# A change to a kernel

A Trainium2 kernel in Tile. Each change is traced through the code before it is run; then its result is given, and at the end why.

## The inputs

From the reference program:

~~~python
kernel_name = 'mk_prb_d1_jaxref_r4_55c6e7'
~~~

The reference program's inputs, by name, type and shape:

~~~text
L0_attn_hidden_states: float32 [4, 2048, 256]
L0_attn_Wq: float32 [256, 256]
L0_attn_Wk: float32 [256, 256]
L0_attn_Wv: float32 [256, 256]
L0_attn_conv_q: float32 [256, 4]
L0_attn_conv_k: float32 [256, 4]
L0_attn_conv_v: float32 [256, 4]
L0_attn_W_init: float32 [1, 16, 16, 16]
L0_attn_ln_gamma: float32 [16]
L0_attn_ln_beta: float32 [16]
L0_attn_Wg: float32 [256, 256]
L0_attn_Wo: float32 [256, 256]
L0_ffn_Wr: float32 [256, 16]
L0_ffn_br: float32 [16]
L0_ffn_W1: float32 [16, 256, 256]
L0_ffn_b1: float32 [16, 256]
L0_ffn_g1: float32 [16, 256]
L0_ffn_be1: float32 [16, 256]
L0_ffn_W2: float32 [16, 256, 256]
L0_ffn_b2: float32 [16, 256]
~~~

## The kernel

This version passes the check below. Parts that the changes do not touch are left out, as marked.

~~~python
from contextlib import ExitStack
import concourse.bass as bass
import concourse.tile as tile
from concourse import mybir
from concourse.masks import make_identity
from concourse._compat import with_exitstack
FP = mybir.dt.float32
I32 = mybir.dt.int32
AF = mybir.ActivationFunctionType
ALU = mybir.AluOpType
AX = mybir.AxisListType
PSUM = bass.MemoryType.PSUM
DRAM = bass.MemoryType.DRAM
PE = mybir.EngineType.PE
DVE = mybir.EngineType.DVE
P = 128
LN_EPS = 1e-5
L2_EPS = 1e-12
@with_exitstack
def titans_moe_kernel(
    ctx: ExitStack,
    tc: tile.TileContext,
# ... lines 23 to 25 left out
):
    nc = tc.nc
    B, L, D = x.shape
    N = B * L
    H = W_init.shape[1]
    DK = W_init.shape[2]
    E = Wr.shape[1]
    KS = conv_q.shape[1]
    HALO = KS - 1
    BLK = 512
    NB = N // BLK
    BPB = L // BLK
    NC = BLK // P
    NTT = N // P
    HH = H // 2
    NS = (2 * N + E * (P - 1)) // P
    xf = x.rearrange("b l d -> (b l) d")
    of = out.rearrange("b l d -> (b l) d")
    SPLIT = 12
    LANES = 3
    const = ctx.enter_context(tc.tile_pool(name="const", bufs=1))
    keep = ctx.enter_context(tc.tile_pool(name="keep", bufs=1))
    stp = ctx.enter_context(tc.tile_pool(name="stp", bufs=2))
    dram = ctx.enter_context(tc.tile_pool(name="dram", bufs=1, space=DRAM))
    pmm = ctx.enter_context(tc.tile_pool(name="pmm", bufs=6, space=PSUM))
    po = ctx.enter_context(tc.tile_pool(name="po", bufs=1, space=PSUM))
    pst = ctx.enter_context(tc.tile_pool(name="pst", bufs=1, space=PSUM))
    def bank():
        return pmm.tile([P, BLK], FP, name="mm")
    RW = D + 1
    xn_d = dram.tile([N, D], FP, name="xn_d")
    NQ = -(-NS // LANES)
    xs_d = dram.tile([P * NQ * LANES, RW], FP, name="xs_d")
    y_d = dram.tile([2 * N + LANES * P, D], FP, name="y_d")
    res_d = dram.tile([SPLIT * BLK, D], FP, name="res_d")
    XB = 2 * BLK
    LATE = (NB - SPLIT) * XB
    SCR = NB * XB
    WSZ = E * 2 * D
    BIG = max(LATE + 2 * WSZ + E * D, SCR + 10 * XB)
    big = keep.tile([P, BIG], FP, name="big")
    SCRN = BIG - SCR
    assert SPLIT % BPB == 0
    scr = big[:, SCR:]
    TAIL = SCRN - 4 * BLK
    osq, sqq = (
        scr[:, TAIL + z * 2 * BLK : TAIL + (z + 1) * 2 * BLK].rearrange(
            "p (o t) -> p o t", o=2
        )
        for z in range(2)
    )
    def at(off, n):
        return big[:, off : off + n]
    def block_at(i):
        return (i - SPLIT) * XB if i >= SPLIT else LATE + i * XB
    xnT = [at(block_at(i), XB).rearrange("p (a t) -> p a t", a=2) for i in range(NB)]
    w1 = at(LATE, WSZ).rearrange("p (e k) -> p e k", e=E)
    w2 = at(LATE + WSZ, WSZ).rearrange("p (e k) -> p e k", e=E)
    b1b = at(LATE + 2 * WSZ, E * D).rearrange("p (e k) -> p e k", e=E)
    def load_w(w, src, j, n, eng):
        es = slice(j * n, (j + 1) * n)
        eng.dma_start(
            out=w[:, es, :].rearrange("p e (a o) -> p e a o", a=2),
            in_=src[es].rearrange("e (a p) o -> p e a o", p=P),
        )
    def load_b1(j):
        es = bass.ts(j, E // 2)
        nc.sync.dma_start(
            out=b1b[:, es, :].rearrange("p e o -> p (e o)"),
            in_=b1[es].rearrange("e o -> (e o)").partition_broadcast(P),
        )
    ident = const.tile([P, P], FP, name="ident")
    make_identity(nc, ident)
    nhalf = const.tile([P, NC], FP, name="nhalf")
    nc.gpsimd.memset(nhalf, -0.5)
    row_i = const.tile([P, NTT, 2], I32, name="row_i")
    nc.gpsimd.iota(row_i, pattern=[[2 * P, NTT], [1, 2]], base=0, channel_multiplier=2)
    pos_i = const.tile([P, 2, NTT], I32, name="pos_i")
    wts = const.tile([P, 2, NTT], FP, name="wts")
    et_i = const.tile([1, NS], I32, name="et_i")
    g1T = const.tile([P, E, 4], FP, name="g1T")
    wr = const.tile([P, 2, E], FP, name="wr")
    brT = const.tile([E, 1], FP, name="brT")
    wT = {}
    def load_weight(n, w, eng):
        j = len(wT)
        wl = at(block_at(NB - 1 - j // 2) + j % 2 * 2 * D, 2 * D).rearrange(
            "p (o i) -> p o i", o=2
        )
        wT[n] = const.tile([P, 2, D], FP, name=f"w{n}T")
        eng.dma_start(out=wl, in_=w.rearrange("(o p) i -> p o i", p=P))
        return wl
    def turn_weight(n, wl):
        pw = bank()
        for a in range(2):
            for o in range(2):
                nc.tensor.transpose(
                    pw[:, a * D + o * P : a * D + (o + 1) * P],
                    wl[:, o, bass.ts(a, P)], ident,
                )
        nc.scalar.copy(wT[n].rearrange("p a o -> p (a o)"), pw)
    cw = {n: const.tile([P, 2, KS], FP, name=f"c{n}") for n in "kqv"}
    bd = const.tile([P, P], FP, name="bd")
    nc.gpsimd.memset(bd, 1.0)
    bd3 = bd.rearrange("p (h d) -> p h d", d=DK)
    nc.gpsimd.affine_select(
        out=bd3, in_=bd3, pattern=[[-DK, HH], [0, DK]], compare_op=ALU.is_ge,
        fill=0.0, base=0, channel_multiplier=1,
    )
    nc.gpsimd.affine_select(
        out=bd3, in_=bd3, pattern=[[DK, HH], [0, DK]], compare_op=ALU.is_ge,
        fill=0.0, base=DK - 1, channel_multiplier=-1,
    )
    cz = const.tile([P, P], FP, name="cz")
    nc.gpsimd.memset(cz, 1.0)
    nc.gpsimd.affine_select(
        out=cz, in_=cz, pattern=[[1, P]], compare_op=ALU.is_ge,
        fill=0.0, base=0, channel_multiplier=-1,
    )
    ex = const.tile([P, NC, 2, P], FP, name="ex")
    exf = ex.rearrange("p c o q -> p (c o q)")
    nc.gpsimd.memset(exf, 1.0)
    ex3 = exf.rearrange("p (c h d) -> p c h d", c=NC, d=DK)
    nc.gpsimd.affine_select(
        out=ex3, in_=ex3, pattern=[[-32, NC], [-1, H], [0, DK]],
        compare_op=ALU.is_equal, fill=0.0, base=0, channel_multiplier=1,
    )
    tiny = const.tile([P, 1], FP, name="tiny")
    nc.gpsimd.memset(tiny, LN_EPS * L2_EPS)
    tiny2 = const.tile([P, 1], FP, name="tiny2")
    nc.gpsimd.memset(tiny2, L2_EPS)
    s0c = const.tile([P, 2, DK], FP, name="s0c")
    s0 = const.tile([P, 2, P], FP, name="s0")
    gb = const.tile([P, 2], FP, name="gb")
    def load_small():
        for n, w in (("k", conv_k), ("v", conv_v), ("q", conv_q)):
            nc.scalar.dma_start(out=cw[n], in_=w.rearrange("(a p) j -> p a j", p=P))
        nc.scalar.dma_start(
            out=s0c, in_=W_init[0].rearrange("(o h) k v -> (h k) o v", o=2)
        )
        for j, w in enumerate((ln_gamma, ln_beta)):
            for h in range(HH):
                nc.sync.dma_start(
                    out=gb[bass.ts(h, DK), j : j + 1],
                    in_=w.rearrange("(d o) -> d o", o=1),
                )
    hm = const.tile([P, HH], FP, name="hm")
    par = const.tile([P, 2], FP, name="par")
    cen = const.tile([P, P], FP, name="cen")
    hv = const.tile([P, 2, 2, 32], FP, name="hv")
    nc.gpsimd.memset(hv, 0.0)
    NVZ = 2
    vzs = [const.tile([P, 2 * H * 32], FP, name=f"vz{r}") for r in range(NVZ)]
    for t in vzs:
        nc.gpsimd.memset(t, 0.0)
    halo = {n: const.tile([P, 2, HALO], FP, name=f"halo_{n}") for n in "kqv"}
    none = const.tile([P, 4], FP, name="none")
    nc.gpsimd.memset(none, 0.0)
    czb = cz.unsqueeze(1).to_broadcast([P, 4, P])
    bdb = bd.unsqueeze(1).to_broadcast([P, 2, P])
    def more_constants():
        for n in "kqv":
            nc.vector.tensor_scalar(
                cw[n][:, :, KS - 1], cw[n][:, :, KS - 1], 1.0, None, ALU.add
            )
        nc.vector.tensor_copy(hm, bd3[:, :, 0])
        nc.vector.tensor_reduce(par, hm.rearrange("p (r j) -> p j r", j=2), AX.X, ALU.add)
        nc.vector.scalar_tensor_tensor(cen, bd, -1.0 / DK, ident, ALU.mult, ALU.add)
        for o in range(2):
            for z, f in enumerate((1.0 / DK, LN_EPS)):
                nc.vector.tensor_scalar(
                    hv[:, z, o, bass.ts(o, HH)], hm, f, None, ALU.mult
                )
        s0m = const.tile([P, 2], FP, name="s0m")
        nc.vector.tensor_reduce(s0m, s0c, AX.X, ALU.add)
        nc.vector.scalar_tensor_tensor(
            s0c, s0m.unsqueeze(2).to_broadcast([P, 2, DK]), -1.0 / DK, s0c,
            ALU.mult, ALU.add,
        )
        for o in range(2):
            nc.vector.tensor_tensor(
                s0[:, o, :].rearrange("p (h d) -> p h d", d=DK), bd3,
                s0c[:, o, :].unsqueeze(1).to_broadcast([P, HH, DK]), ALU.mult,
            )
    TE = NTT * E
    logit = scr[:, 0:TE].rearrange("p (t e) -> p t e", e=E)
    XT = NC * D
    assert TE + 4 * XT + 2 * BLK <= SCRN
    def ln_load(i):
        o_ = TE + (i % 2) * 2 * XT
        xt = scr[:, o_ : o_ + XT].rearrange("p (c d) -> p c d", c=NC)
        nc.sync.dma_start(
            out=xt, in_=xf[bass.ts(i, BLK), :].rearrange("(c p) d -> p c d", p=P)
        )
    def ln(i, sp):
        rows = bass.ts(i, BLK)
        o_ = TE + (i % 2) * 2 * XT
        xt = scr[:, o_ : o_ + XT].rearrange("p (c d) -> p c d", c=NC)
        xn = scr[:, o_ + XT : o_ + 2 * XT].rearrange("p (c d) -> p c d", c=NC)
        o_ = TE + 4 * XT + (i % 2) * BLK
        lgT = scr[0:E, o_ : o_ + BLK]
        st = sp.tile([P, NC, 6], FP, name="st")
        mv = sp.tile([P, NC, 2], FP, name="mv")
        for c in range(NC):
            nc.vector.bn_stats(st[:, c, :], xt[:, c, :])
            nc.vector.bn_aggr(mv[:, c, :], st[:, c, :])
        ve = sp.tile([P, NC], FP, name="ve")
        nc.vector.tensor_scalar(ve, mv[:, :, 1], LN_EPS, None, ALU.add)
        rs = sp.tile([P, NC], FP, name="rs")
        nc.gpsimd.tensor_tensor(rs, ve, nhalf, ALU.pow)
        mr = sp.tile([P, NC], FP, name="mr")
        nc.vector.scalar_tensor_tensor(mr, mv[:, :, 0], -1.0, rs, ALU.mult, ALU.mult)
        for c in range(NC):
            nc.scalar.activation(
# ... lines 240 to 242 left out
        nc.scalar.dma_start(
            out=xn_d[rows, :].rearrange("(c p) d -> p c d", p=P), in_=xn
        )
        if i + 2 < NB:
# ... lines 247 to 260 left out
        pt = bank()
# ... lines 262 to 269 left out
    def routing(qp):
        room = {"at": TE, "end": 7 * TE}
        def take(n):
            o_ = room["at"]
            room["at"] += n
            assert room["at"] <= room["end"]
            return scr[:, o_ : o_ + n]
        def big_():
            return take(TE).rearrange("p (t e) -> p t e", e=E)
# ... lines 279 to 281 left out
        def small():
            return take(NTT)
        def over_e(t):
            return t.unsqueeze(2).to_broadcast([P, NTT, E])
# ... lines 286 to 307 left out
        )
        def first_max(src, k):
            m = small()
            nc.vector.tensor_reduce(m, src, AX.X, ALU.max)
# ... lines 312 to 337 left out
        yield
        def scan(src, n, mk):
            cur, s, r = src, 1, 0
            while s < n:
                nxt = mk(r)
                nc.vector.tensor_copy(nxt[:, 0:s], cur[:, 0:s])
                nc.vector.tensor_tensor(
                    nxt[:, s:n], cur[:, s:n], cur[:, 0 : n - s], ALU.add
                )
                yield
                cur, s, r = nxt, 2 * s, r + 1
            return cur
# ... lines 350 to 395 left out
        sm = small()
# ... lines 397 to 419 left out
        yield
    def name(ins):
        return ins.ins if isinstance(ins, bass.BassInstruction) else ins
    def wait_for(ins, others):
        for o in others:
            tc.add_manual_dep(
                name(ins), o.name,
                mybir.DependencyInfo(
                    mybir.DependencyClass.Sync, mybir.DependencyReason.DATA
                ),
                reason="rows of several scatters",
            )
    def scatter_rows(done, dst, index, src):
        ins = nc.gpsimd.indirect_dma_start(
            out=dst[:, :],
# ... lines 435 to 439 left out
        ins = name(ins)
# ... lines 441 to 443 left out
        if len(done) >= LANES:
            wait_for(ins, done[-LANES:][:1])
        done.append(ins)
    xs_done, y_done = [], []
    NXT = 7
# ... lines 449 to 454 left out
    def load_rows(g):
        t = xt2[g % NXT]
        nc.sync.dma_start(
            out=t[:, :, 0:D],
            in_=xn_d[bass.ts(g, P), :].unsqueeze(1).to_broadcast([P, 2, D]),
        )
# ... lines 461 to 475 left out
    def empty_row():
        nc.gpsimd.memset(empty, 0.0)
        nc.gpsimd.iota(
            empty[:, :, D : D + 1].bitcast(I32), pattern=[[P, LANES], [1, 1]],
            base=2 * N, channel_multiplier=1,
        )
    A = {}
    G = {}
    state = {}
    todo = {"ln": 2, "route": None, "scatter": None}
    def tick():
        if todo["scatter"] is not None:
            if next(todo["scatter"], "end") == "end":
                todo["scatter"] = None
    def tick_behind(ins):
        if todo["scatter"] is not None:
            n = len(xs_done)
            tick()
            if len(xs_done) > n:
                wait_for(xs_done[-1], [name(ins)])
    def over_d(t, n):
        return t.unsqueeze(2).to_broadcast([P, n, DK])
    def values(t):
        return t.rearrange("p (a s d) -> p a s d", s=4, d=DK)[:, :, 0:4:3, :]
    def project(i, n, bp):
        a_ = A.setdefault(i, {})
        zT = bp.tile([P, 2, BLK], FP, name=f"{n}T", bufs=1 if n == "v" else 2)
        a_[n] = zT
        for o in range(2):
            pp = bank()
            for a in range(2):
                nc.tensor.matmul(
                    pp, wT[n][:, a, bass.ts(o, P)], xnT[i][:, a, :],
                    start=(a == 0), stop=(a == 1),
                )
            raw = bp.tile([P, HALO + BLK], FP, name="raw")
            nc.scalar.copy(
                raw[:, 0:HALO], halo[n][:, o, :] if i % BPB > 0 else none[:, 0:HALO]
            )
            nc.scalar.copy(raw[:, HALO:], pp)
            if i % BPB < BPB - 1:
                nc.scalar.copy(halo[n][:, o, :], pp[:, BLK - HALO :])
            acc = bp.tile([P, BLK], FP, name="acc")
            nc.scalar.activation(
                acc, pp, AF.Copy, scale=cw[n][:, o, KS - 1 : KS]
            )
            for j in range(KS - 1):
                nc.vector.scalar_tensor_tensor(
                    acc, raw[:, j : j + BLK], cw[n][:, o, j : j + 1], acc,
                    ALU.mult, ALU.add,
                )
            nc.scalar.activation(zT[:, o, :], acc, AF.Silu)
            tick()
    def keys(i, bp):
        a_ = A[i]
        kt = bp.tile([P, NC, D], FP, name="kt")
        ss = bp.tile([P, NC, H], FP, name="ss", bufs=1)
        for u in range(2):
            pt = bank()
            for c in range(2):
                for o in range(2):
                    nc.tensor.transpose(
                        pt[:, c * D + o * P : c * D + (o + 1) * P],
                        a_["k"][:, o, bass.ts(2 * u + c, P)], ident,
                    )
            nc.scalar.copy(kt[:, 2 * u : 2 * u + 2, :].rearrange("p c d -> p (c d)"), pt)
            sq = bp.tile([P, BLK], FP, name="sqk", bufs=1)
            nc.scalar.activation(sq, pt, AF.Square)
            nc.vector.tensor_reduce(
                ss[:, 2 * u : 2 * u + 2, :].rearrange("p c h -> p (c h)"),
                sq.rearrange("p (h d) -> p h d", d=DK), AX.X, ALU.add,
            )
        a_["kt"], a_["ss"] = kt, ss
    def keys_root(i, bp):
        ss = A[i]["ss"]
        nc.scalar.activation(ss, ss, AF.Sqrt, bias=tiny2)
    def keys_rest(i, bp):
        rn = bp.tile([P, NC, H], FP, name="rn")
        nc.vector.reciprocal(rn, A[i]["ss"])
        A[i]["rn"] = rn
    def vals(i, u):
        a_ = A[i]
        a_.setdefault("vz", [])
        pt = bank()
        for c in range(2):
            for o in range(2):
                nc.tensor.matmul(
                    pt[:, c * D + o * P : c * D + (o + 1) * P],
                    a_["v"][:, o, bass.ts(2 * u + c, P)], cen,
                    start=True, stop=True,
                )
        vz = vzs[(2 * i + u) % NVZ]
        rn = a_["rn"][:, 2 * u : 2 * u + 2, :].rearrange("p c h -> p (c h)")
        nc.vector.tensor_tensor(
            values(vz),
            pt.rearrange("p (a s d) -> p a s d", s=2, d=DK),
            over_d(rn, 2 * H).rearrange("p (a s) d -> p a s d", s=2),
            ALU.mult,
        )
        for c in range(2):
            a_["vz"].append(vz[:, c * H * 32 : (c + 1) * H * 32])
    def mask_q(g, cp):
        i, c = divmod(g, NC)
        qm = cp.tile([P, 2, 2, P], FP, name="qm")
        ins = nc.gpsimd.tensor_tensor(
            qm, A[i]["q"][:, :, bass.ts(c, P)].unsqueeze(2).to_broadcast([P, 2, 2, P]),
            par.unsqueeze(1).unsqueeze(3).to_broadcast([P, 2, 2, P]), ALU.mult,
        )
        if todo["scatter"] is not None:
            tc.keep_in_program_order(ins)
        A[i].setdefault("qm", {})[c] = qm
        if c % 2 == 0:
            tick()
    def scores(g, cp):
        i, c = divmod(g, NC)
        a_, cols = A[i], bass.ts(c, P)
        qm = a_["qm"].pop(c)
        ps = [bank() for r in range(4)]
        for o in range(2):
            for r in range(4):
                rows = bass.ts(r, 32)
                nc.tensor.matmul(
                    ps[r][:, bass.ts(o, 2 * P)], a_["k"][rows, o, cols], qm[rows, o, :, :],
                    start=True, stop=True,
                )
        sm = []
        for r in range(4):
            s = cp.tile([P, 2, 2, P], FP, name="sm", bufs=8)
            ins = nc.vector.tensor_tensor(
                s.rearrange("p o j q -> p (o j) q"),
                ps[r].rearrange("p (z q) -> p z q", q=P), czb, ALU.mult,
            )
            sm.append(s)
            if r % 2 == 0:
                tick_behind(ins)
        G[g] = sm
    def mix(g, bp, cp):
        i, c = divmod(g, NC)
        a_, cols, sm = A[i], bass.ts(c, P), G.pop(g)
        in_seq = g % (BPB * NC)
        vz = a_["vz"][c]
        if in_seq == 0:
            state["p"] = pst.tile([P, 2, P], FP, name="st")
            state["s"] = s0
        pu = state["p"]
        if c % 2 == 0:
            a_["pso"] = po.tile([P, 2, 2, P], FP, name="pso")
        pso = a_["pso"]
        for o in range(2):
            nc.tensor.matmul(
                pso[:, o, c % 2, :], state["s"][:, o, :], a_["q"][:, o, cols],
                start=(c % 2 == 0 and o == 0), stop=False, skip_group_check=True,
            )
        for o in range(2):
            for j in range(2):
                for r in range(4):
                    h = o * HH + 2 * r + j
                    nc.tensor.matmul(
                        pso[bass.ts(r, 32), o, c % 2, :], vz[:, bass.ts(h, 32)],
                        sm[r][:, o, j, :],
                        start=False, stop=(j == 1), skip_group_check=True,
                    )
        if in_seq == 0:
            for o in range(2):
                nc.tensor.matmul(
                    pu[:, o, :], ident, s0[:, o, :],
                    start=(o == 0), stop=False, skip_group_check=True,
                )
        if in_seq < BPB * NC - 1:
            for o in range(2):
                nc.tensor.matmul(
                    pu[:, o, :], a_["kt"][:, c, bass.ts(o, P)],
                    values(vz)[:, bass.ts(o, 4)],
                    start=False, stop=True, skip_group_check=True,
                )
            s2 = stp.tile([P, 2, P], FP, name="s")
            ins = nc.vector.tensor_tensor(s2, pu, bdb, ALU.mult)
            state["s"] = s2
            tick_behind(ins)
        if c == 0:
            a_["oc"] = bp.tile([P, 2, BLK], FP, name="oc", bufs=2)
        if c % 2 == 1:
            to = slice((c - 1) * P, (c + 1) * P)
            src = pso.rearrange("p o c q -> p o (c q)")
            nc.scalar.copy(a_["oc"][:, :, to], src)
            nc.scalar.activation(osq[:, :, to], src, AF.Square)
    def q_squares(i):
        for o in range(2):
            nc.scalar.activation(sqq[:, o, :], A[i]["q"][:, o, :], AF.Square)
    def sums(i, cs):
        pv = bank()
        for z, t in enumerate((osq, sqq)):
            for o in range(2):
                for c in cs:
                    nc.tensor.matmul(
                        pv[bass.ts(c, 32), 0:P], hv[:, z, o, :], t[:, o, bass.ts(c, P)],
                        start=(z == 0 and o == 0), stop=(z == 1 and o == 1),
                        skip_group_check=True,
                    )
        A[i]["pv"] = pv
    def sums_root(i, cs, bp):
        a_ = A[i]
        rows = slice(cs[0] * 32, (cs[-1] + 1) * 32)
        if "sd" not in a_:
            a_["sd"] = bp.tile([P, P], FP, name="sd", bufs=1)
        nc.scalar.activation(
            a_["sd"][rows, :], a_["pv"][rows, 0:P], AF.Sqrt, bias=tiny[rows, :]
        )
    def norm_root(i, cs):
        rows = slice(cs[0] * 32, (cs[-1] + 1) * 32)
        rs = A[i]["sd"]
        nc.vector.reciprocal(rs[rows, :], rs[rows, :])
    def norm_out(i, cs):
        a_ = A[i]
        rows = slice(cs[0] * 32, (cs[-1] + 1) * 32)
        to = slice(cs[0] * P, (cs[-1] + 1) * P)
        n = len(cs) * P
        rs = a_["sd"]
        oc = a_["oc"]
        for o in range(2):
            pb = bank()
            for z, c in enumerate(cs):
                nc.tensor.matmul(
                    pb[:, bass.ts(z, P)], ex[rows, c, o, :], rs[rows, :],
                    start=True, stop=True,
                )
            nc.vector.scalar_tensor_tensor(
                oc[:, o, to], oc[:, o, to], gb[:, 0:1], pb[:, 0:n], ALU.mult, ALU.mult
            )
        for o in range(2):
            pg = bank()
            for a in range(2):
                nc.tensor.matmul(
                    pg[:, 0:n], wT["g"][:, a, bass.ts(o, P)], xnT[i][:, a, to],
                    start=(a == 0), stop=(a == 1),
                )
            nc.vector.scalar_tensor_tensor(
                oc[:, o, to], oc[:, o, to], gb[:, 1:2], pg[:, 0:n], ALU.add, ALU.mult
            )
    def rows2(t, u):
        return t[bass.ts(u, 2 * P), :].rearrange("(c p) d -> p c d", p=P)
    def y_at(u):
        j = u % 3 if u < SPLIT * NC // 2 else 3 + u % 3
        return at(SCR + j * 4 * D, 4 * D).rearrange("p (z d) -> p z d", z=4)
    def r_at(u):
        return at(SCR + 24 * D + u % 3 * 2 * D, 2 * D).rearrange("p (c d) -> p c d", c=2)
    assert 30 * D <= TAIL
    def gather(u):
        ins = nc.sync.dma_start(
            out=y_at(u).rearrange("p (c k) d -> p c k d", k=2),
            in_=y_d[u * 4 * P : (u + 1) * 4 * P, :].rearrange(
                "(c p k) d -> p c k d", p=P, k=2
            ),
        )
        wait_for(ins, y_done[-LANES:])
    def experts_out(u, r, behind):
        y = y_at(u)
        for z in range(4):
            c, k = divmod(z, 2)
            w = wts[:, k, 2 * u + c : 2 * u + c + 1]
            if behind:
                nc.scalar.activation(y[:, z, :], y[:, z, :], AF.Copy, scale=w)
            else:
                nc.vector.scalar_tensor_tensor(
                    r[:, c, :], y[:, z, :], w, r[:, c, :], ALU.mult, ALU.add
                )
        if behind:
            yk = y.rearrange("p (c k) d -> p c k d", k=2)
            for k in range(2):
                nc.gpsimd.tensor_tensor(r, r, yk[:, :, k, :], ALU.add)
        nc.sync.dma_start(out=rows2(of, u), in_=r)
    def ahead(u, cp):
        xr = cp.tile([P, 2, D], FP, name="xr")
        nc.sync.dma_start(out=xr, in_=rows2(xf, u))
        if 2 * u >= SPLIT * NC:
            gather(u)
        A[2 * u // NC].setdefault("xr", {})[u] = xr
    def project_out(u):
        i, c = divmod(2 * u, NC)
        a_ = A[i]
        xr = a_["xr"].pop(u)
        py = bank()
        for c_ in range(2):
            for o in range(2):
                nc.tensor.matmul(
                    py[:, bass.ts(c_, D)], a_["oc"][:, o, bass.ts(c + c_, P)],
                    wT["o"][:, o, :], start=(o == 0), stop=(o == 1),
                )
        nc.vector.tensor_tensor(xr, py.rearrange("p (c d) -> p c d", c=2), xr, ALU.add)
        if i < SPLIT:
            nc.sync.dma_start(out=rows2(res_d, u), in_=xr)
        else:
            experts_out(u, xr, False)
        if c == NC - 2:
            del A[i]
    def finish_early():
        n = SPLIT * NC // 2
        for u in range(n + 2):
            if u < n:
                gather(u)
                nc.sync.dma_start(out=r_at(u), in_=rows2(res_d, u))
            if u >= 2:
                experts_out(u - 2, r_at(u - 2), True)
            yield
    def attention(first, last, bp, cp, beside):
        every = list(range(NC))
        project(first, "k", bp)
        beside(-4)
        keys(first, bp)
        keys_root(first, bp)
        keys_rest(first, bp)
        project(first, "v", bp)
        beside(-3)
        project(first, "q", bp)
        vals(first, 0)
        beside(-2)
        mask_q(first * NC, cp)
        project(first + 1, "k", bp)
        beside(-1)
        for st in range((last - first) * NC):
            g = first * NC + st
            i, c = divmod(g, NC)
            prev, more, more2 = i > first, i + 1 < last, i + 2 < last
            if c < NC - 1:
                mask_q(g + 1, cp)
            scores(g, cp)
            if st >= 1:
                mix(g - 1, bp, cp)
            if c == 0:
                vals(i, 1)
                if more:
                    project(i + 1, "v", bp)
            elif c == 1:
                if more:
                    keys(i + 1, bp)
                if prev:
                    sums(i - 1, every)
                if more:
                    project(i + 1, "q", bp)
                    keys_root(i + 1, bp)
                if prev:
                    sums_root(i - 1, every, bp)
                    norm_root(i - 1, every)
                if more:
                    keys_rest(i + 1, bp)
            elif c == 2:
                if more:
                    vals(i + 1, 0)
                if prev:
                    for j in range(NC // 2):
                        ahead((i - 1) * NC // 2 + j, cp)
                    norm_out(i - 1, every)
            else:
                if more:
                    mask_q(g + 1, cp)
                if more2:
                    project(i + 2, "k", bp)
                if prev:
                    for j in range(NC // 2):
                        project_out((i - 1) * NC // 2 + j)
                q_squares(i)
            beside(st)
        i = last - 1
        for cs in (every[:2], every[2:]):
            u = (i * NC + cs[0]) // 2
            ahead(u, cp)
            if cs[0] > 0:
                mix(last * NC - 1, bp, cp)
            sums(i, cs)
            sums_root(i, cs, bp)
            norm_root(i, cs)
            norm_out(i, cs)
            project_out(u)
        beside((last - first) * NC)
    with ExitStack() as ph:
        bp = ph.enter_context(tc.tile_pool(name="bp", bufs=2))
        cp = ph.enter_context(tc.tile_pool(name="cp", bufs=2))
        sp = ph.enter_context(tc.tile_pool(name="sp", bufs=2))
        qp = ph.enter_context(tc.tile_pool(name="qp", bufs=1))
        ln_load(0)
        nc.scalar.dma_start(out=wr, in_=Wr.rearrange("(a p) e -> p a e", p=P))
        nc.scalar.dma_start(out=brT, in_=br.rearrange("(e o) -> e o", o=1))
        wk = load_weight("k", Wk, nc.scalar)
# ... lines 859 to 869 left out
        for n, w in (("q", wq), ("g", wg), ("o", wo)):
            turn_weight(n, w)
        def beside(st):
            if st == 4 * NC - 1:
                load_w(w1, W1, 0, E // 4, nc.sync)
            for j in range(1, 4):
                if st == (2 * j + 2) * NC + 2:
                    load_w(w1, W1, j, E // 4, nc.sync)
            if st == 10 * NC + 2:
                load_w(w2, W2, 0, E // 4, nc.sync)
            if todo["ln"] < NB:
                for _ in range(2):
                    ln(todo["ln"], sp)
                    todo["ln"] += 1
                return
            if todo["route"] is None:
                todo["route"] = routing(qp)
            if st == NC + 2:
                empty_row()
            elif NC + 2 < st <= NC + 10:
                t0, t1 = (j * NQ // 8 for j in (st - NC - 3, st - NC - 2))
                for q in range(LANES):
                    nc.scalar.dma_start(
                        out=xs_d.rearrange("(t q p) w -> p q t w", q=LANES, p=P)[
                            :, q, t0:t1, :
                        ],
                        in_=empty[:, q, :].unsqueeze(1).to_broadcast([P, t1 - t0, RW]),
                    )
            if todo["route"] != "done":
                for _ in range(4):
                    if next(todo["route"], "end") == "end":
                        todo["route"] = "done"
                        load_b1(0)
                        load_b1(1)
                        break
            elif st >= NC + 10 and not xs_done and todo["scatter"] is None:
                todo["scatter"] = scatter()
        attention(0, SPLIT, bp, cp, beside)
        while todo["scatter"] is not None:
            tick()
    with ExitStack() as ph:
        wp = ph.enter_context(tc.tile_pool(name="wp", bufs=1, reuse_waits="tile"))
        mp = ph.enter_context(tc.tile_pool(name="mp", bufs=3, reuse_waits="tile"))
        b2b = wp.tile([P, E, D], FP, name="b2b")
# ... lines 914 to 919 left out
        gl = wp.tile([E, 2, D], FP, name="gl")
        nc.sync.dma_start(out=gl[:, 0, :], in_=g1)
        nc.sync.dma_start(out=gl[:, 1, :], in_=be1)
        pg = bank()
        for j in range(2):
            for a in range(2):
                nc.tensor.transpose(
                    pg[:, bass.ts(2 * j + a, E)], gl[:, j, bass.ts(a, P)], ident[:E, :E]
                )
        nc.vector.tensor_copy(
            g1T.rearrange("p e j -> p j e"),
            pg[:, 0 : 4 * E].rearrange("p (j e) -> p j e", e=E),
        )
        M = {}
        def fetch(t):
            xg = mp.tile([P, RW], FP, name="xg", bufs=10)
            ins = nc.sync.dma_start(out=xg, in_=xs_d[bass.ts(t, P), :])
            wait_for(ins, xs_done[-LANES:])
            M[t] = {"xg": xg}
        def spare(t):
            pool, name = ((po, "pso"), (pst, "st"))[t % 2]
            return pool.tile([P, D], FP, name=f"pt{t % 2}", tag=name)
        def turn(t):
            d_ = M[t]
            pt = spare(t)
            for a in range(2):
                nc.tensor.transpose(pt[:, bass.ts(a, P)], d_["xg"][:, bass.ts(a, P)], ident)
            xT = mp.tile([P, 2, P], FP, name="xTs")
            nc.scalar.copy(xT.rearrange("p a t -> p (a t)"), pt[:, 0:D])
            d_["xT"] = xT
        def up(t):
            d_ = M[t]
            d_["e_pe"], d_["e_v"] = (
                nc.values_load(
                    et_i[0:1, t : t + 1], engines=(eng,), min_val=0, max_val=E - 1,
                    skip_runtime_bounds_check_because="clamped to the experts",
                )
                for eng in (PE, DVE)
            )
            e_v = d_["e_v"]
            pu = bank()
            for a in range(2):
                nc.tensor.matmul(
                    pu[:, 0:D], d_["xT"][:, a, :],
                    w1[:, bass.ds(d_["e_pe"], 1), bass.ts(a, D)].rearrange(
                        "p e o -> p (e o)"
# ... lines 966 to 968 left out
            hs = mp.tile([P, D], FP, name="hs")
            nc.vector.tensor_tensor(
                hs, pu[:, 0:D],
                b1b[:, bass.ds(e_v, 1), :].rearrange("p e o -> p (e o)"), ALU.add,
            )
            st = mp.tile([P, 6], FP, name="hst")
            nc.vector.bn_stats(st, hs)
            mv = mp.tile([P, 2], FP, name="hmv")
            nc.vector.bn_aggr(mv, st)
            ve = mp.tile([P, 1], FP, name="hve")
            nc.vector.tensor_scalar(ve, mv[:, 1:2], LN_EPS, None, ALU.add)
            rs = mp.tile([P, 1], FP, name="hrs")
            nc.gpsimd.tensor_tensor(rs, ve, nhalf[:, 0:1], ALU.pow)
            gt = mp.tile([P, 4], FP, name="gt", bufs=6)
            nc.vector.tensor_copy(
# ... lines 984 to 986 left out
        def norm(t):
            d_ = M[t]
            hn = mp.tile([P, D], FP, name="hn")
            nc.vector.tensor_scalar(
                hn, d_["hs"], d_["mv"][:, 0:1], d_["rs"], ALU.subtract, ALU.mult
            )
            d_["hn"] = hn
        def bend(t):
            d_ = M[t]
            pt = bank()
            for a in range(2):
                nc.tensor.transpose(pt[:, bass.ts(a, P)], d_["hn"][:, bass.ts(a, P)], ident)
            hT = mp.tile([P, 2, P], FP, name="hTs")
            for a in range(2):
                nc.scalar.activation(
                    hT[:, a, :], pt[:, bass.ts(a, P)], AF.Gelu,
                    bias=d_["gt"][:, 2 + a : 3 + a], scale=d_["gt"][:, a : a + 1],
                )
            d_["hT"] = hT
        def down(t):
# ... lines 1007 to 1016 left out
            ys = mp.tile([P, D], FP, name="ys", bufs=5)
# ... lines 1018 to 1029 left out
    with ExitStack() as ph:
        bp = ph.enter_context(tc.tile_pool(name="bp2", bufs=2, reuse_waits="tile"))
        cp = ph.enter_context(tc.tile_pool(name="cp2", bufs=2, reuse_waits="tile"))
        early = finish_early()
        def beside2(st):
            for _ in range(1 if st % 2 else 2):
                next(early, None)
# ... lines 1037 to 1039 left out
_INS = [
# ... lines 1041 to 1046 left out
_OUTS = [((4, 2048, 256), "float32")]
def kernel(**inputs):
# ... lines 1049 to 1055 left out
    for name in _INS:
        a = _np.ascontiguousarray(inputs[name])
        arrays[f"in_{name}_dram"] = a
        args.append(nc.dram_tensor(f"in_{name}_dram", a.shape, _mybir.dt.from_np(a.dtype), kind="ExternalInput").ap())
    for i, (shape, dtype) in enumerate(_OUTS):
        dt = _mybir.dt.from_np(_np.dtype(dtype))
        args.append(nc.dram_tensor(f"out_{i}_dram", shape, dt, kind="ExternalOutput").ap())
# ... lines 1063 to 1068 left out
~~~

## The check

Each version is built for the chip and then run in the instruction-level simulator with its race detector on. The run must end, and the outputs must be finite and agree with the reference within bounds. A version can fail by a data race, a semaphore race, a deadlock, NaN or inf, wrong values, a read of memory that it has not written, or a refusal by the build. The simulator fills memory that was never written with NaN and refuses most reads of bytes that still belong to an earlier tile. Tile gives a tile its slot at its first write; tiles of one tag take their slots in the order in which the code first writes them, while other ready work may be reordered; a deadlock over slots is found when the kernel is built.

## Change 1, to the kernel above

~~~diff
--- before.py
+++ after.py
@@ -38,6 +38,7 @@
     NC = BLK // P
     NTT = N // P
     HH = H // 2
+    C = P // 2
     NS = (2 * N + E * (P - 1)) // P
     xf = x.rearrange("b l d -> (b l) d")
     of = out.rearrange("b l d -> (b l) d")
@@ -45,9 +46,9 @@
     LANES = 3
     const = ctx.enter_context(tc.tile_pool(name="const", bufs=1))
     keep = ctx.enter_context(tc.tile_pool(name="keep", bufs=1))
-    stp = ctx.enter_context(tc.tile_pool(name="stp", bufs=2))
+    stp = ctx.enter_context(tc.tile_pool(name="stp", bufs=1))
     dram = ctx.enter_context(tc.tile_pool(name="dram", bufs=1, space=DRAM))
-    pmm = ctx.enter_context(tc.tile_pool(name="pmm", bufs=6, space=PSUM))
+    pmm = ctx.enter_context(tc.tile_pool(name="pmm", bufs=5, space=PSUM))
     po = ctx.enter_context(tc.tile_pool(name="po", bufs=1, space=PSUM))
     pst = ctx.enter_context(tc.tile_pool(name="pst", bufs=1, space=PSUM))
     def bank():
@@ -142,6 +143,11 @@
         out=cz, in_=cz, pattern=[[1, P]], compare_op=ALU.is_ge,
         fill=0.0, base=0, channel_multiplier=-1,
     )
+    cz2 = const.tile([P, C], FP, name="cz2")
+    for a in range(2):
+        nc.gpsimd.tensor_copy(
+            cz2[bass.ts(a, C), :], cz[bass.ts(a, C), bass.ts(a, C)]
+        )
     ex = const.tile([P, NC, 2, P], FP, name="ex")
     exf = ex.rearrange("p c o q -> p (c o q)")
     nc.gpsimd.memset(exf, 1.0)
@@ -181,8 +187,10 @@
     halo = {n: const.tile([P, 2, HALO], FP, name=f"halo_{n}") for n in "kqv"}
     none = const.tile([P, 4], FP, name="none")
     nc.gpsimd.memset(none, 0.0)
-    czb = cz.unsqueeze(1).to_broadcast([P, 4, P])
-    bdb = bd.unsqueeze(1).to_broadcast([P, 2, P])
+    czb = cz2.unsqueeze(1).to_broadcast([P, 8, C])
+    bdb = (
+        bd.rearrange("p (r v) -> p r v", r=4).unsqueeze(1).to_broadcast([P, 8, 4, 32])
+    )
     def more_constants():
         for n in "kqv":
             nc.vector.tensor_scalar(
@@ -588,77 +596,129 @@
             tick()
     def scores(g, cp):
         i, c = divmod(g, NC)
-        a_, cols = A[i], bass.ts(c, P)
-        qm = a_["qm"].pop(c)
-        ps = [bank() for r in range(4)]
+        a_ = A[i]
+        ps = [bank().rearrange("p (c o z) -> p c o z", c=2, o=2) for r in range(4)]
+        for u in range(2):
+            qm = a_["qm"].pop(c + u)
+            for o in range(2):
+                for a in range(2):
+                    at_ = (c + u) * P + a * C
+                    for r in range(4):
+                        rows = bass.ts(r, 32)
+                        nc.tensor.matmul(
+                            ps[r][bass.ts(a, C), u, o, :],
+                            a_["k"][rows, o, at_ : at_ + C],
+                            qm[rows, o, :, bass.ts(a, C)],
+                            start=True, stop=True,
+                        )
+        sm = []
+        for r in range(4):
+            s = cp.tile([P, 2, 2, 2, C], FP, name="sm", bufs=6)
+            ins = nc.vector.tensor_tensor(
+                s.rearrange("p c o j q -> p (c o j) q"),
+                ps[r].rearrange("p c o (j q) -> p (c o j) q", j=2), czb, ALU.mult,
+            )
+            sm.append(s)
+            tick_behind(ins)
+        G[g] = sm
+    def kv(g, halves, regions):
+        i, c = divmod(g, NC)
+        rows = slice(halves[0] * C, (halves[-1] + 1) * C)
+        n = len(regions)
+        v = values(A[i]["vz"][c])
         for o in range(2):
             for r in range(4):
-                rows = bass.ts(r, 32)
                 nc.tensor.matmul(
-                    ps[r][:, bass.ts(o, 2 * P)], a_["k"][rows, o, cols], qm[rows, o, :, :],
-                    start=True, stop=True,
-                )
-        sm = []
-        for r in range(4):
-            s = cp.tile([P, 2, 2, P], FP, name="sm", bufs=8)
-            ins = nc.vector.tensor_tensor(
-                s.rearrange("p o j q -> p (o j) q"),
-                ps[r].rearrange("p (z q) -> p z q", q=P), czb, ALU.mult,
-            )
-            sm.append(s)
-            if r % 2 == 0:
-                tick_behind(ins)
-        G[g] = sm
-    def mix(g, bp, cp):
+                    state["p"][bass.ts(r, 32), regions[0] : regions[-1] + 1, o, :],
+                    A[i]["kt"][rows, c, o * P + r * 32 : o * P + (r + 1) * 32],
+                    v[rows, o * 4 + r].unsqueeze(1).to_broadcast([len(halves) * C, n, 2, DK]),
+                    start=False, stop=True, skip_group_check=True,
+                )
+    def begins(g):
+        return g % (BPB * NC) == 0
+    def sums_whole(g):
+        if begins(g):
+            state["p"] = pst.tile([P, BLK], FP, name="st")[:, 0 : 8 * 32].rearrange(
+                "p (z o v) -> p z o v", z=4, o=2
+            )
+            for o in range(2):
+                for r in range(4):
+                    nc.tensor.matmul(
+                        state["p"][bass.ts(r, 32), :, o, :], ident[:, bass.ts(r, 32)],
+                        s0[:, o, bass.ts(r, 32)].unsqueeze(1).to_broadcast([P, 4, 32]),
+                        start=(o == 0), stop=False, skip_group_check=True,
+                    )
+        else:
+            kv(g - 2, (0, 1), (0,))
+            kv(g - 1, (0, 1), (0, 1, 2))
+        kv(g, (0, 1), (2, 3))
+    def sums_first(g):
+        kv(g, (0,), (1,))
+        kv(g + 1, (0,), (3,))
+    def sums_second(g):
+        if not begins(g):
+            kv(g - 2, (1,), (1,))
+            kv(g - 1, (1,), (3,))
+        s = stp.tile([P, 4, 2, P], FP, name="s")
+        ins = nc.vector.tensor_tensor(
+            s.rearrange("p z o (r v) -> p (z o) r v", r=4),
+            state["p"].rearrange("p z o v -> p (z o) v").unsqueeze(2).to_broadcast(
+                [P, 8, 4, 32]
+            ),
+            bdb, ALU.mult,
+        )
+        state["s"] = s
+        tick_behind(ins)
+        tick()
+    def mix(g, then, bp, cp):
         i, c = divmod(g, NC)
-        a_, cols, sm = A[i], bass.ts(c, P), G.pop(g)
-        in_seq = g % (BPB * NC)
-        vz = a_["vz"][c]
-        if in_seq == 0:
-            state["p"] = pst.tile([P, 2, P], FP, name="st")
-            state["s"] = s0
-        pu = state["p"]
-        if c % 2 == 0:
-            a_["pso"] = po.tile([P, 2, 2, P], FP, name="pso")
-        pso = a_["pso"]
-        for o in range(2):
-            nc.tensor.matmul(
-                pso[:, o, c % 2, :], state["s"][:, o, :], a_["q"][:, o, cols],
-                start=(c % 2 == 0 and o == 0), stop=False, skip_group_check=True,
-            )
-        for o in range(2):
-            for j in range(2):
-                for r in range(4):
-                    h = o * HH + 2 * r + j
-                    nc.tensor.matmul(
-                        pso[bass.ts(r, 32), o, c % 2, :], vz[:, bass.ts(h, 32)],
-                        sm[r][:, o, j, :],
-                        start=False, stop=(j == 1), skip_group_check=True,
-                    )
-        if in_seq == 0:
+        a_, sm = A[i], G.pop(g)
+        pso = [
+            po.tile([P, BLK], FP, name=f"pso{a}")[:, 0 : 2 * P].rearrange(
+                "p (o c q) -> p o c q", o=2, c=2
+            )
+            for a in range(2)
+        ]
+        for u in range(2):
+            for a in range(2):
+                at_ = (c + u) * P + a * C
+                for o in range(2):
+                    for r in range(4):
+                        nc.tensor.matmul(
+                            pso[a][bass.ts(r, 32), o, u, :],
+                            state["s"][:, 2 * u + a, o, bass.ts(r, 32)],
+                            a_["q"][:, o, at_ : at_ + C],
+                            start=(u == 0 and o == 0), stop=False,
+                            skip_group_check=True,
+                        )
+        if then is not None:
+            sums_whole(then)
+            sums_first(then)
+        for u in range(2):
+            vz = a_["vz"][c + u]
             for o in range(2):
-                nc.tensor.matmul(
-                    pu[:, o, :], ident, s0[:, o, :],
-                    start=(o == 0), stop=False, skip_group_check=True,
-                )
-        if in_seq < BPB * NC - 1:
-            for o in range(2):
-                nc.tensor.matmul(
-                    pu[:, o, :], a_["kt"][:, c, bass.ts(o, P)],
-                    values(vz)[:, bass.ts(o, 4)],
-                    start=False, stop=True, skip_group_check=True,
-                )
-            s2 = stp.tile([P, 2, P], FP, name="s")
-            ins = nc.vector.tensor_tensor(s2, pu, bdb, ALU.mult)
-            state["s"] = s2
-            tick_behind(ins)
+                for j in range(2):
+                    for a in range(2):
+                        for r in range(4):
+                            h = o * HH + 2 * r + j
+                            nc.tensor.matmul(
+                                pso[a][bass.ts(r, 32), o, u, :],
+                                vz[bass.ts(a, C), bass.ts(h, 32)],
+                                sm[r][bass.ts(a, C), u, o, j, :],
+                                start=False, stop=(j == 1), skip_group_check=True,
+                            )
+        if then is not None:
+            sums_second(then)
         if c == 0:
             a_["oc"] = bp.tile([P, 2, BLK], FP, name="oc", bufs=2)
-        if c % 2 == 1:
-            to = slice((c - 1) * P, (c + 1) * P)
-            src = pso.rearrange("p o c q -> p o (c q)")
-            nc.scalar.copy(a_["oc"][:, :, to], src)
-            nc.scalar.activation(osq[:, :, to], src, AF.Square)
+        for a in range(2):
+            for to, f in ((a_["oc"], AF.Copy), (osq, AF.Square)):
+                nc.scalar.activation(
+                    to.rearrange("p o (c a q) -> p o c a q", c=NC, a=2)[
+                        :, :, c : c + 2, a, :
+                    ],
+                    pso[a], f,
+                )
     def q_squares(i):
         for o in range(2):
             nc.scalar.activation(sqq[:, o, :], A[i]["q"][:, o, :], AF.Square)
@@ -789,18 +849,22 @@
         project(first, "q", bp)
         vals(first, 0)
         beside(-2)
-        mask_q(first * NC, cp)
+        for u in range(2):
+            mask_q(first * NC + u, cp)
+        sums_whole(first * NC)
+        sums_first(first * NC)
+        sums_second(first * NC)
         project(first + 1, "k", bp)
         beside(-1)
         for st in range((last - first) * NC):
             g = first * NC + st
             i, c = divmod(g, NC)
             prev, more, more2 = i > first, i + 1 < last, i + 2 < last
-            if c < NC - 1:
-                mask_q(g + 1, cp)
-            scores(g, cp)
-            if st >= 1:
-                mix(g - 1, bp, cp)
+            if c % 2 == 0:
+                scores(g, cp)
+            elif c < NC - 1:
+                for u in range(2):
+                    mask_q(g + 1 + u, cp)
             if c == 0:
                 vals(i, 1)
                 if more:
@@ -827,20 +891,21 @@
                     norm_out(i - 1, every)
             else:
                 if more:
-                    mask_q(g + 1, cp)
+                    for u in range(2):
+                        mask_q(g + 1 + u, cp)
                 if more2:
                     project(i + 2, "k", bp)
                 if prev:
                     for j in range(NC // 2):
                         project_out((i - 1) * NC // 2 + j)
                 q_squares(i)
+            if c % 2 == 1:
+                mix(g - 1, g + 1 if c < NC - 1 or more else None, bp, cp)
             beside(st)
         i = last - 1
         for cs in (every[:2], every[2:]):
             u = (i * NC + cs[0]) // 2
             ahead(u, cp)
-            if cs[0] > 0:
-                mix(last * NC - 1, bp, cp)
             sums(i, cs)
             sums_root(i, cs, bp)
             norm_root(i, cs)
@@ -937,8 +1002,8 @@
             wait_for(ins, xs_done[-LANES:])
             M[t] = {"xg": xg}
         def spare(t):
-            pool, name = ((po, "pso"), (pst, "st"))[t % 2]
-            return pool.tile([P, D], FP, name=f"pt{t % 2}", tag=name)
+            pool, name = ((po, "pso0"), (po, "pso1"), (pst, "st"))[t % 3]
+            return pool.tile([P, BLK], FP, name=f"pt{t % 3}", tag=name)
         def turn(t):
             d_ = M[t]
             pt = spare(t)
~~~

### Trace

**Step 1. The hunks in order.**
- `C = P // 2` is 64.
- `stp` goes to bufs=1 and `pmm` to bufs=5.
- `cz2` [128, 64] is added on GpSimd. `czb` becomes [P, 8, 64] and `bdb` becomes [P, 8, 4, 32].
- `scores` handles two chunks at once in 64-row halves. `sm` has 6 slots.
- `kv`, `begins`, `sums_whole`, `sums_first` and `sums_second` are new. They touch tag `st` (one bank) and `s` [P, 4, 2, P].
- `mix` takes a pair and uses tags `pso0` and `pso1`.
- `attention` issues `mask_q`, `scores` and `mix` per pair. The tail `mix` is gone.
- `spare` rotates over three tags.

**Step 2. Space.** The PSUM pools now hold 5 + 2 (`pso0`, `pso1`) + 1 (`st`) = 8 banks, which the Trainium skill's PSUM page gives as the whole. In SBUF an `sm` tile is still 512 words, so 8 to 6 slots saves 4096 bytes. `s` goes from 2 × 1024 to 4096, costing 2048, and `cz2` costs 256. The total shrinks.

**Step 3. Is the mask right and written?** `cz` is one where q ≥ p. `cz2[bass.ts(a, C), :]` copies the diagonal block of each half, on the same partitions, so rows 64 to 127 hold q ≥ p−64. GpSimd touches SBUF only. The copy follows the select that makes `cz`, and Tile orders the DVE readers behind it.

**Step 4. Scores.** For g=0, `ps[r]` is one bank viewed as (2, 2, 128). Each matmul has K=32 at partition 32r, M=64 at output partition 64a and N=2·64=128. Row tile r writes only bank `ps[r]`, so different row tiles never share a bank. Every matmul has `start=True` and nothing accumulates, so a cleared bit loses nothing. Four banks are taken from five; the fifth serves `project` or `sums`, whose `pv` is freed by `sums_root`. `project` needs one bank at a time, so no two holders wait on each other.

**Step 5. Slots of `qm` and `sm`.** Before the loop `mask_q` fills chunks 0 and 1 and `scores(0)` pops both. At c=1 chunks 2 and 3 are masked, and at c=3 the next block's 0 and 1, whose `q` was projected at c=1. Two slots suffice. `sm` for pair 0 takes slots 0–3 and pair 2 takes 4, 5, 0, 1; the reuse waits on `mix(0)`, written at the step before. Is there a cycle through the scatters? `tick_behind` makes a scatter wait for an already written DVE instruction, and the `mask_q` calls kept behind that scatter are later ones. No edge points back.

**Step 6. Are the four states right?** Regions are z = 2u+a. At a sequence start all four get s0. Then z2 and z3 add whole chunk g, z1 adds its first half, and z3 adds the first half of g+1. Those are the states before each 64-row piece.

At the next pair, old z0 lacks both old chunks, and `(0,)` and `(0, 1, 2)` add them. z1 lacks the second half of g−2 and all of g−1; `kv(g - 2, (1,), (1,))` gives the first. z2 lacks g−1, and z3 lacks the second half of g−1, given by `(1,), (3,)`. Each region reaches the same sum before the new pair's terms. The sums close.

**Step 7. Compact layout.** Row 32r+k of `st` holds a 32-column strip for one head pair. The left operand is `kt` columns o·128+32r to +32, the right one is value pair o·4+r broadcast over n regions; output [32, n, 32] matches n·2·16. `sums_second` repeats the strip over four column groups and `bdb` keeps the 16×16 blocks. `s` therefore equals the old block-diagonal form. The initial `ident[:, bass.ts(r, 32)]` picks the same rows of s0. The DVE operands need three free dims, as `vals` already has, and one PSUM input each.

**Step 8. Accumulation bits.** In `st`, o=0 starts once per quadrant r; o=1 finds clear bits and overwrites, and later `kv` adds. In `pso[a]`, `start=(u == 0 and o == 0)` runs once per quadrant; the other (o, u) columns overwrite, and score products then add. No second start meets an open group in either bank. The mid-group DVE read of `st` is tracked by Tile, and the skill permits a synchronised one.

**Step 9. Can different row tiles meet in one bank?** In the score products a=0 uses rows 0–63 into `pso0` and a=1 rows 64–127 into `pso1`, so each bank sees one half. In `st`, `sums_first` uses rows 0–63 and `sums_second` rows 64–127. The skill's PSUM page names two different row tiles in one bank and quadrant as a collision that queue order alone does not prevent. As written, the state sum is issued between full-K work, then 64 score products lie between the halves, many alternating on both row halves; the TensorE page says matmuls start and end in program order, so the first half has long finished. At a sequence start `sums_second` issues no `kv`. The next pair begins with K=128 products. A scheduler hoisting `sums_second` over unready score products could narrow the distance; nothing printed shows this, though no explicit edge forbids it. `scores` is a full step earlier, which favours readiness.

**Step 10. Lifetimes of `vz`, `kt`, `s`.** `vzs[0]` holds chunks 0 and 1. Its last use is the mix at c=1 (scores and `kv` of g−2, g−1), and `vals(i+1, 0)` writes it at c=2. `vzs[1]` is last used at c=3 and rewritten at the next c=0. `kt(i+1)` comes at c=1 and replaces `kt(i-1)`, last read at c=3 of i−1. At c=3, `then` in block i+1 finds `kt` (c=1) and `vz` (c=2). The single `s` slot is written after the state matmuls that read it are issued, so its wait is on earlier PE work only. `del A[i]` for i−1 precedes no read of it.

**Step 11. Outputs.** The ACT view `[:, :, c : c + 2, a, :]` is [P, 2, 2, 64], matching `pso[a]`; the two halves and two pairs cover all 512 columns of `oc` and `osq`. `sums(i-1)` reads `osq` at c=1 before that step's `mix` rewrites it. For g=47 `then` is None; the second call starts at 48, a multiple of 16, so `begins` holds. The last `mix` runs at c=3, before the tail's `sums`, replacing the removed call.

**Step 12. `spare`.** Tiles of [P, 512] on three tags match their slot sizes, and only the 256 written columns are read. `down` is partly left out; its bank use is not shown and is not guessed.

**Step 13. Weighing.** No certain fault was met. The riskiest new access is the pair of half-row updates to `st`; splitting `sums_first(then)` from `sums_second(then)` around the score products closes it as written, and only a reordering would make it a PSUM conflict. The forecast is a pass, with a bank conflict as the runner-up.

Verdict before the run: it passes the check (chance of passing: 72 in 100).

### Result

The version failed with a data race.

~~~text
PsumBankConflict: PSUM bank conflict (core 0): PE WRITE(st_689) and the earlier PE WRITE(st_689) both use PSUM bank 7, partitions 0-31, and nothing orders them: the earlier instruction is PE instruction #837 and engine PE is only synchronized with PE instructions through #753. PSUM collision: two Tensor Engine matmuls from different row tiles (stationary operands at SBUF partitions 0 and 64, tiling mode 64x32) write the same PSUM bank quadrant (partitions 0-31 and 0-31) without ordering. The PE array runs different row tiles of one tiling mode concurrently; on trn2 this is NRT error 1004 (PSUM_COLLISION) at 4 or more fp32 columns per matmul and silently wrong sums at 1-2 columns.
Prior Instruction I-1870 :  PE Matmult out=[dt.float32@st_689_set+224:[[512, 32], [1, 32]]] in=[dt.float32@vz1_124_set+768:[[1024, 64], [48, 2], [1, 16]], dt.float32@kt_1008_set+896:[[1024, 64], [1, 32]]] start_tensor_calc=False stop_tensor_calc=True tile_size=(64, 32) tile_position=(0, 0) 
Current Instruction I-1938 :  PE Matmult out=[dt.float32@st_689_set+64:[[512, 32], [1, 32]]] in=[dt.float32@vz0_123_set+65536:[[1024, 64], [48, 2], [1, 16]], dt.float32@kt_1008_set+65536:[[1024, 64], [1, 32]]] start_tensor_calc=False stop_tensor_calc=True tile_size=(64, 32) tile_position=(64, 0) 
~~~

## Trying a fix

Step 9 named this collision but trusted distance. `st_689+224` is region 3, `o=1`, `r=0` from `sums_first`, rows 0; `+64` is region 1, `o=0`, `r=0` from `kv(g - 2, (1,), (1,))`, row 64. Synchronization reaches #753, not #837. Reseeding from state region 2 removes every row-64 write to `st`.

~~~diff
--- before.py
+++ after.py
@@ -638,18 +638,20 @@
         return g % (BPB * NC) == 0
     def sums_whole(g):
+        seed = s0
         if begins(g):
             state["p"] = pst.tile([P, BLK], FP, name="st")[:, 0 : 8 * 32].rearrange(
                 "p (z o v) -> p z o v", z=4, o=2
             )
-            for o in range(2):
-                for r in range(4):
-                    nc.tensor.matmul(
-                        state["p"][bass.ts(r, 32), :, o, :], ident[:, bass.ts(r, 32)],
-                        s0[:, o, bass.ts(r, 32)].unsqueeze(1).to_broadcast([P, 4, 32]),
-                        start=(o == 0), stop=False, skip_group_check=True,
-                    )
         else:
-            kv(g - 2, (0, 1), (0,))
-            kv(g - 1, (0, 1), (0, 1, 2))
+            seed = state["s"][:, 2, :, :]
+        for o in range(2):
+            for r in range(4):
+                nc.tensor.matmul(
+                    state["p"][bass.ts(r, 32), :, o, :], ident[:, bass.ts(r, 32)],
+                    seed[:, o, bass.ts(r, 32)].unsqueeze(1).to_broadcast([P, 4, 32]),
+                    start=(o == 0), stop=False, skip_group_check=True,
+                )
+        if not begins(g):
+            kv(g - 1, (0, 1), (0, 1, 2, 3))
         kv(g, (0, 1), (2, 3))
     def sums_first(g):
@@ -657,7 +659,4 @@
         kv(g + 1, (0,), (3,))
     def sums_second(g):
-        if not begins(g):
-            kv(g - 2, (1,), (1,))
-            kv(g - 1, (1,), (3,))
         s = stp.tile([P, 4, 2, P], FP, name="s")
         ins = nc.vector.tensor_tensor(
~~~

Only full-K products and row-0 halves write `st`, so its two 64-row tiles cannot meet. Region 2 holds the state after chunk g−2; adding g−1 to all four regions restores the intended sums. The seed reads `s` before its single slot is rewritten, and `start` clears bits only after DVE read the old bank. No space is added. Repeated identity products might round, and later faults may be hidden, but a pass is likely. Chance of passing: 84 in 100.

The patched version passed the check.

The pass shows that the check now finds no conflict and accepts the values; the version was not run on a chip. The fault is cured: no half-row product at rows 64–127 writes `st`. The four 64-row states stay, but the uninterrupted sum in PSUM is given up, since each later pair restarts `st` from `s` through an identity product. The score products already keep each half in its own bank, `pso0` or `pso1`.

## Why change 1 failed

The rule, from the Trainium skill's PSUM page: writes from different row tiles of one tiling mode to one bank and quadrant must not overlap in time, and software has to synchronize them. The check does not count queue order as that synchronization. Before the change each state update read all 128 rows of `kt`, so only one row tile wrote the state bank.

Chip harm is unclear: 32 columns exceed the message's threshold, but 67 matmuls separate the pair in the written order, and the TensorE page says matmuls complete in program order.

The trace in hindsight. Step 9 went wrong. It quoted the right rule, then closed the case with "the first half has long finished", and step 13 added that "only a reordering would make it a PSUM conflict". Distance in the queue was taken for an order. The message names I-1870 as the earlier write and I-1938 as the later one, so the written order of the two was kept, and the check still failed.

The printed code showed it: in `mix`, `sums_first(then)`, the 64 products and the `kv` calls at the head of `sums_second(then)` are all PE work, and no wait on another engine's use of those results precedes `kv(g - 2, (1,), (1,))`. The DVE read of `st` comes only after both halves.

Steps 6 and 8 hold for the sums and the bits, but neither asks which row tiles make the additions. The patched version reaches the same sums without separate products for the second halves, which its full-row products include.

To carry over. When matmuls from different row tiles of one tiling mode write one PSUM bank and quadrant, as the row halves of a split matmul do, look for a wait that orders the second write after the first has completed, for example one through another engine. Intervening matmuls on PE do not count as such a wait for the checker. A separate bank for each row tile needs no such wait.
